# Eight-head attention with residual, then single-head attention, both after group normalisation

A Trainium2 kernel in raw Bass, and a series of changes to it. Each change is traced through the code, then its result is given.

The kernel first splits the weights into high and low float32r parts, then runs eight-head attention over eight batches, then a single-head attention over the result, each fed by a group normalisation. In the eight-head part, `U` = 32 units of 256 query columns are pipelined over a step `s`: the tensor engine fills a two-slot PSUM ring `slot` with projections and scores, the Vector engine takes maxima, reciprocals and low parts, the Scalar engine takes exponentials and high parts, and GpSimd normalises `probs`. The normalised tiles are transposed through `turn` into `pt_hi` and `pt_lo` and multiplied with `vt` into `mix`, whose two partition halves are summed into `o_mid`, one 64-partition half per head. Each pair of heads is then split into `o_hi` and `o_lo` for the output projection. Every engine runs its own in-order program, and hand-written semaphore counts, scaled by the batch `b`, order the reuse of buffers between engines.

## The inputs

The reference program's inputs, by name, type and shape:

~~~text
x: float32 [8, 512, 32, 32]
L0_conv_gn_w: float32 [512]
L0_conv_gn_b: float32 [512]
L0_conv_qkv_w: float32 [1536, 512]
L0_conv_out_w: float32 [512, 512]
L0_conv_out_b: float32 [512]
L1_conv_gn_scale: float32 [512]
L1_conv_gn_bias: float32 [512]
L1_conv_wq: float32 [512, 512]
L1_conv_bq: float32 [512]
L1_conv_wk: float32 [512, 512]
L1_conv_bk: float32 [512]
L1_conv_wv: float32 [512, 512]
L1_conv_bv: float32 [512]
L1_conv_wp: float32 [512, 512]
L1_conv_bp: float32 [512]
~~~

## The kernel

This version passes the check below. Parts that the changes do not touch are left out, as marked.

~~~python
from contextlib import ExitStack
import concourse.bass as bass
from concourse import mybir
ALU = mybir.AluOpType
ACT = mybir.ActivationFunctionType
F32 = mybir.dt.float32
F32R = mybir.dt.float32r
AX_X = mybir.AxisListType.X
P = 128
B, C, N = 8, 512, 1024
KT = C // P
JT = N // P
HEADS, HD = 8, 64
PAIRS = HEADS // 2
QU = 256
TILES = QU // P
UNITS = N // QU
HALF = 512
TURNS = JT // 2
PROBS = 4
SCALE = float(C) ** -0.5
EPS0, EPS1 = 1e-5, 1e-6
GROUPS = 32
V_GNW, V_GNB, V_OB, V_GS, V_GB, V_BQ, V_BK, V_BV, V_BP = range(9)
W_QK, W_V, W_O, W_Q1, W_K1, W_P1, W_V1 = 0, 8, 12, 16, 20, 24, 28
CHUNKS = W_Q1
def f(ap):
    return ap.bitcast(F32)
def wait(eng, sem, value):
    if isinstance(value, int) and value <= 0:
        return
    eng.wait_ge(sem, value)
def wait_apart(eng, sem, value, passed):
    eng.wait_ge(sem, value)
    eng.sem_inc(passed, 1)
# ... lines 36 to 52 left out
    def slot(self, it):
        return self.pos[it] % 2
    def full(self, b, it):
        return b * self.per_full + (len(self.pre) + self.pos[it] + 1)
    def act_done(self, b, it):
        return b * self.per_act + (self.pre_act[-1] + self.act[self.pos[it] + 1])
    def dve_done(self, b, it):
        return b * self.per_dve + (self.pre_dve[-1] + self.dve[self.pos[it] + 1])
    def act_before(self, b):
        return b * self.per_act + self.pre_act[-1]
    def dve_before(self, b):
        return b * self.per_dve + self.pre_dve[-1]
# ... lines 65 to 84 left out
def split_weights(nc, x, w_in, v_in, t_in, scratch, w_m_dram, vecs, tables, b2, norm, n_hi, n_lo):
    with ExitStack() as ctx:
        def sb(name, shape, dt=F32):
            return ctx.enter_context(nc.sbuf_tensor(name, shape, dt))
        def sem(name):
            return ctx.enter_context(nc.semaphore(name))
# ... lines 91 to 97 left out
        prod = ctx.enter_context(nc.psum_tensor("w_prod", [P, KT, HALF], F32))
        bias = ctx.enter_context(nc.psum_tensor("w_bias", [P, HALF], F32))
        group = ctx.enter_context(nc.psum_tensor("first_group", [P, 2, HALF], F32))
# ... lines 101 to 111 left out
            def load(g):
                sp.dma_start(raw[:, g % 2], w_in[:, 4 * g:4 * g + 4, :]).then_inc(loaded[g % 2], 16)
            def store(g):
                sp.wait_ge(lo_done, g + 1)
                sp.dma_start(scratch[:, 4 * g:4 * g + 4], f(both[:, g % 2])).then_inc(stored[g % 2], 16)
# ... lines 117 to 134 left out
        def _(act):
            def hi(g):
                act.wait_ge(loaded[g % 2], 16 * (g // 2 + 1))
                if g >= 2:
                    act.wait_ge(stored[g % 2], 16 * (g // 2))
                nc.scalar.activation(both[:, g % 2, :, 0, :], raw[:, g % 2], ACT.Copy).then_inc(hi_done, 1)
            hi(0)
            hi(1)
# ... lines 143 to 146 left out
            act.wait_ge(prod_done, 1)
            nc.scalar.activation(w_m[:], prod[:, :, :], ACT.Copy).then_inc(prod_copied, 1)
        @block.vector
        def _(dve):
# ... lines 151 to 168 left out
            dve.wait_ge(bias_done, 1)
            nc.vector.tensor_tensor(b2[:], bias[:, 0:KT], vecs[:, V_BP, :], ALU.add).then_inc(b2_done, 1)
            dve.wait_ge(b2_done, 1)
        @block.tensor
# ... lines 173 to 187 left out
        @block.gpsimd
        def _(pool):
            pool.wait_ge(small_in, 32)
            norm.power(pool, group_read, 2)
            for ct in range(KT):
                norm.tile_lo(pool, 0, ct, first_x[:, ct], n_hi[:, ct], n_lo[:, ct])
class Norm:
    CHAIN = 6
# ... lines 196 to 216 left out
    def half_stats(self, ct, k, x):
        self.nc.vector.bn_stats(self.stats[:, ct, k, :], x[:, k * HALF:(k + 1) * HALF]).then_inc(self.halves, 1)
    def join_halves(self, dve, n, ct):
        v = self.nc.vector
# ... lines 221 to 226 left out
    def mean_matmul(self, pe, n, out):
        pe.wait_ge(self.tiles, n * KT + KT)
        return self.nc.tensor.matmul(out, self.averager, self.mv[:, :, 0], start=True, stop=True)
    def after_means(self, dve, n, psum, released, released_count):
# ... lines 231 to 237 left out
        dve.wait_ge(self.chain, n * self.CHAIN + 2)
        v.tensor_tensor(self.var[:], self.var[:], self.mv[:, :, 1], ALU.add).then_inc(self.chain, 1)
    def var_matmul(self, pe, n, out):
        pe.wait_ge(self.chain, n * self.CHAIN + 3)
        return self.nc.tensor.matmul(out, self.averager, self.var[:], start=True, stop=True)
    def after_vars(self, second, psum, released):
        self.nc.vector.tensor_scalar(self.vareps[:], psum, self.affine[second][2], None, ALU.add).then_inc(released, 1)
    def power(self, pool, released, released_count):
        pool.wait_ge(released, released_count)
        self.nc.gpsimd.tensor_tensor(self.rstd[:], self.vareps[:], self.minus_half, ALU.pow
                                     ).then_inc(self.rstd_ready, 1)
# ... lines 249 to 261 left out
    def tile_mid(self, dve, n, ct, x):
        dve.wait_ge(self.chain, n * self.CHAIN + 6)
        dve.wait_ge(self.hi_done, n * KT + (ct + 1))
        self.nc.vector.tensor_scalar(x, x, self.a[:, ct:ct + 1], self.b[:, ct:ct + 1], ALU.mult, ALU.add
                                     ).then_inc(self.mid_done, 1)
    def tile_lo(self, pool, n, ct, x, hi, out):
        pool.wait_ge(self.mid_done, n * KT + (ct + 1))
        self.nc.gpsimd.tensor_tensor(out, x, f(hi), ALU.subtract).then_inc(self.lo_done, 1)
def three(nc, out, w_hi, w_lo, m_hi, m_lo, first, last):
    nc.tensor.matmul(out, w_hi, m_hi, start=first, stop=False)
    nc.tensor.matmul(out, w_hi, m_lo, start=False, stop=False)
    return nc.tensor.matmul(out, w_lo, m_hi, start=False, stop=last)
def attend_heads(nc, x, x1, scratch, vecs, ident, norm, n_hi, n_lo):
    with ExitStack() as ctx:
        def sb(name, shape, dt=F32):
            return ctx.enter_context(nc.sbuf_tensor(name, shape, dt))
        def sem(name):
            return ctx.enter_context(nc.semaphore(name))
        U = HEADS * UNITS
        TILES_KEPT = 6
        LAG = 2
        BEHIND = 3
# ... lines 284 to 286 left out
        q_st = sb("q_st", [P, 2, N], F32R)
        k_hi = sb("k_hi", [P, 2, N], F32R)
        k_lo = sb("k_lo", [P, 2, N], F32R)
        probs = sb("probs", [P, TILES_KEPT, N])
        pt_hi = sb("pt_hi", [P, TURNS, 2, QU], F32R)
        pt_lo = sb("pt_lo", [P, TURNS, 2, QU], F32R)
        side = sb("side", [P, N])
        o_mid = sb("o_mid", [P, 2, N])
        o_hi = sb("o_hi", [P, PAIRS, N], F32R)
        o_lo = sb("o_lo", [P, PAIRS, N], F32R)
        x_in = sb("x_in", [P, 2, N])
        neg_max = sb("neg_max", [P, TILES_KEPT])
        total = sb("total", [P, TILES_KEPT])
        inverse = sb("inverse", [P, TILES_KEPT])
        slot = ctx.enter_context(nc.psum_tensor("slot", [P, 2, 2 * HALF], F32))
        turn = ctx.enter_context(nc.psum_tensor("turn", [P, 2, 2, QU], F32))
        mix = ctx.enter_context(nc.psum_tensor("mix", [P, 2, HALF], F32))
# ... lines 304 to 317 left out
        inverse_ready = sem("inverse_ready")
        probs_ready = sem("probs_ready")
        turn_full = sem("turn_full")
        turn_hi = sem("turn_hi")
        turn_lo = sem("turn_lo")
        mixed = sem("mixed")
        mix_read = sem("mix_read")
        mix_added = sem("mix_added")
        pair_hi = sem("pair_hi")
        pair_lo = sem("pair_lo")
        STATS_AT, MEANS_AT, VARS_AT, COEF_AT, NORM_AT = 4, 22, 24, 25, 27
        def projected_at(s):
            if s >= U:
                return HEADS, s - U
            if s % 2 == 0 and s // UNITS + 1 < HEADS:
                return s // UNITS + 1, (s % UNITS) // 2
            return None
# ... lines 335 to 351 left out
        def x_count(b, k):
            return b * (8 * 2 * KT) + 16 * (k // 2 + 1)
        def x1_tile(m):
            return (4, 5, 2, 3)[m]
        block = ctx.enter_context(nc.Block())
        @block.sync
        def _(sp):
            def load_x(b, last, i):
                if last:
                    sp.wait_ge(y_stored[i], 16)
                source = x1[0] if last else x[b + 1]
                sp.dma_start(x_in[:, i % 2], source[i * P:(i + 1) * P, :]).then_inc(x_loaded[i % 2], 16)
            def load_qk(h):
                sp.dma_start(f(w_qk[:, h % 2].rearrange("p a k m -> p (a k m)")),
                             scratch[:, W_QK + h % HEADS].rearrange("p a n -> p (a n)")).then_inc(qk_loaded[h % 2], 16)
            def load_vo(c, chunk, loaded):
                sp.dma_start(f(w_vo[:, c]), scratch[:, chunk + c]).then_inc(loaded[c], 16)
            def k_hi_again(r, b, h, half):
                cols = slice(half * HALF, (half + 1) * HALF)
                sp.wait_ge(act_released, r.act_done(b, ("QK", h, half)) if h else 1 + half)
                sp.dma_start(f(k_hi[0:HD, h % 2, cols]), f(k_hi[HD:P, h % 2, cols])).then_inc(k_hi_twice, 16)
            for c in range(2):
                load_qk(c)
            for c in range(4):
                load_vo(c, W_V, v_loaded)
            for half in range(2):
                k_hi_again(ring, 0, 0, half)
            def body(b, last):
                r = ring_last if last else ring
                def store(m):
                    sp.wait_ge(dve_released, r.dve_done(b, ("OUT", m)))
                    sp.dma_start(x1[b, m * P:(m + 1) * P, :], probs[:, x1_tile(m), :]).then_inc(y_stored[m], 16)
                if isinstance(b, int) and b == 0:
                    sp.wait_ge(slot_full, len(pre))
                else:
                    sp.wait_ge(slot_full, b * ring.per_full + (ring.full(0, ("QK", HEADS, 1)) - ring.per_full))
                load_qk(2)
                k_hi_again(r, b, 1, 0)
                for i in range(2):
                    sp.wait_ge(norm.lo_done, b * KT + (KT - 1 + i))
                    load_x(b, last, i)
                sp.wait_ge(slot_full, r.full(b, ("V", JT // 2 - 1)))
                for c in range(4):
                    load_vo(c, W_O, o_loaded)
                k_hi_again(r, b, 1, 1)
                sp.wait_ge(slot_full, r.full(b, ("QK", 1, 1)))
                load_qk(3)
                for h in range(4, HEADS + 2):
                    for half in range(2):
                        k_hi_again(r, b, h - 2, half)
                    if h < HEADS or not last:
                        sp.wait_ge(slot_full, r.full(b, ("QK", h - 2, 1)))
                        load_qk(h)
                    if h in (4, 5):
                        i = h - 2
                        sp.wait_ge(norm.tiles, b * KT + (KT + i - 1))
                        load_x(b, last, i)
                    if h in (6, 7):
                        i = h - 6
                        sp.wait_ge(norm.tiles, b * KT + (2 * KT - 1 + i))
                        load_x(b, last, i)
                for i in range(2, KT):
                    sp.wait_ge(norm.lo_done, b * KT + (KT + i - 1))
                    load_x(b, last, i)
                for m in range(KT):
                    if m == 2 and not last:
                        for half in range(2):
                            k_hi_again(r, b, HEADS, half)
                    sp.wait_ge(turn_full, b * (TURNS * U) + TURNS * (U - (2 if m < 2 else 0)))
                    sp.dma_start(probs[:, x1_tile(m), :], x[b, m * P:(m + 1) * P, :]).then_inc(r_loaded[m], 16)
                for m in range(KT):
                    if not last:
                        sp.wait_ge(slot_full, r.full(b, ("OUT", m)))
                        load_vo(m, W_V, v_loaded)
                    if m >= 1:
                        store(m - 1)
                store(KT - 1)
# ... lines 429 to 432 left out
        def _(pe):
            def project_qk(r, b, h, half, kts):
# ... lines 435 to 437 left out
                for kt in kts:
                    if kt == 0 and half == 0:
                        pe.wait_ge(qk_loaded[h % 2], b * (8 * HEADS) + 16 * (h // 2 + 1))
                    if kt == 0 and h:
                        r.wait_free(pe, act_released, dve_released, b, item)
                    if h % HEADS == 0 and half == 0:
                        pe.wait_ge(norm.lo_done, (b + (h // HEADS)) * KT + (kt + 1))
                    mm = three(nc, slot[:, at, 0:HALF], w_qk[:, h % 2, 0, kt], w_qk[:, h % 2, 1, kt],
                               n_hi[:, kt, cols], n_lo[:, kt, cols], kt == 0, kt == KT - 1)
                if kt == KT - 1:
                    mm.then_inc(slot_full, 1)
            pe.wait_ge(zeroed, 1)
            for half in range(2):
                project_qk(ring, 0, 0, half, range(KT))
            def body(b, last):
                r = ring_last if last else ring
                def project_v(i):
                    r.wait_free(pe, act_released, dve_released, b, ("V", i))
                    for kt in range(KT):
                        if i == 0:
                            pe.wait_ge(v_loaded[kt], b * 16 + 16)
                        for jj in range(2):
                            js = slice((2 * i + jj) * P, (2 * i + jj + 1) * P)
                            mm = three(nc, slot[:, r.slot(("V", i)), jj * HALF:(jj + 1) * HALF],
                                       n_hi[:, kt, js], n_lo[:, kt, js],
                                       w_vo[:, kt, 0, :], w_vo[:, kt, 1, :], kt == 0, kt == KT - 1)
                    mm.then_inc(slot_full, 1)
                def scores(u, t):
                    h = u // UNITS
# ... lines 467 to 469 left out
                        pe.wait_ge(act_released, r.act_before(b))
                        pe.wait_ge(dve_released, r.dve_before(b))
                    elif u % UNITS == 0 and t == 0:
                        pe.wait_ge(act_released, r.act_done(b, ("QK", h, 1)))
                        pe.wait_ge(dve_released, r.dve_done(b, ("QK", h, 1)))
                    if u % UNITS == 0 and t == 0:
                        pe.wait_ge(k_hi_twice, b * (16 * 2 * HEADS) + 16 * (2 * h + 2))
                    for half in range(2):
                        cols = slice(half * HALF, (half + 1) * HALF)
                        out = slot[:, r.slot(("S", u, t)), cols]
                        nc.tensor.matmul(out, q_st[:, h % 2, at:at + P], k_hi[:, h % 2, cols], start=True, stop=False)
                        mm = nc.tensor.matmul(out, q_st[:, h % 2, at:at + P], k_lo[:, h % 2, cols],
                                              start=False, stop=True)
                    mm.then_inc(slot_full, 1)
                def turn_item(u, a):
                    if a == 0:
                        pe.wait_ge(probs_ready, b * (TILES * U) + TILES * (u + 1))
                    wait(pe, turn_lo, b * (TURNS * U) + (TURNS * u + a - 1))
                    for jj in range(2):
                        for t in range(TILES):
# ... lines 490 to 493 left out
                def mix_item(k):
                    u, a = k // TURNS, k % TURNS
                    pe.wait_ge(turn_lo, b * (TURNS * U) + (k + 1))
                    if k == 0:
                        pe.wait_ge(dve_released, r.dve_done(b, ("V", JT // 2 - 1)))
                    if a == 0:
                        wait(pe, mix_read, b * U + (u - 1))
                    for n, part in enumerate((pt_hi, pt_lo)):
                        for jj in range(2):
                            mm = nc.tensor.matmul(mix[:, u % 2, 0:QU], vt[:, 2 * a + jj, u // UNITS, :], part[:, a, jj, :],
                                                  start=(n == 0 and a + jj == 0),
                                                  stop=(n == 1 and a == TURNS - 1 and jj == 1))
                    mm.then_inc(mixed, 1)
                def project_out(m, pairs):
# ... lines 508 to 511 left out
                    for kt in pairs:
                        if m == 0:
                            pe.wait_ge(pair_lo, b * PAIRS + (kt + 1))
                        for half in range(2):
                            cols = slice(half * HALF, (half + 1) * HALF)
                            mm = three(nc, slot[:, r.slot(("OUT", m)), cols], w[:, 0, kt], w[:, 1, kt],
                                       o_hi[:, kt, cols], o_lo[:, kt, cols], kt == 0, kt == PAIRS - 1)
                    if PAIRS - 1 in pairs:
                        mm.then_inc(slot_full, 1)
                def group_stats(s, product):
                    r.wait_free(pe, act_released, dve_released, b, ("GN", s))
                    product(pe, b + 1, slot[:, r.slot(("GN", s)), 0:KT]).then_inc(slot_full, 1)
                for s in range(U + LAG):
                    part = projected_at(s)
# ... lines 526 to 555 left out
        def _(act):
            def qk_hi(r, b, h, half):
                at = r.slot(("QK", h, half)) if h else half
                act.wait_ge(slot_full, r.full(b, ("QK", h, half)) if h else 1 + half)
                cols = slice(half * HALF, (half + 1) * HALF)
                nc.scalar.activation(q_st[0:HD, h % 2, cols], slot[0:HD, at, 0:HALF], ACT.Copy, scale=SCALE
                                     ).then_inc(q_hi_ready, 1)
                nc.scalar.activation(k_hi[HD:P, h % 2, cols], slot[HD:P, at, 0:HALF], ACT.Copy).then_inc(act_released, 1)
            for half in range(2):
                qk_hi(ring, 0, 0, half)
            def body(b, last):
                r = ring_last if last else ring
                def v_hi(i):
                    act.wait_ge(slot_full, r.full(b, ("V", i)))
                    for jj in range(2):
                        src = slot[:, r.slot(("V", i)), jj * HALF:(jj + 1) * HALF].rearrange("p (g e d) -> p g e d", g=PAIRS, e=2)
                        dst = vt[:, 2 * i + jj].rearrange("p (g e) (w d) -> p g (e w) d", e=2, w=2)[:, :, 0:4:3]
                        done = nc.scalar.activation(dst, src, ACT.Copy)
                    done.then_inc(act_released, 1)
                def exponentials(u, t):
                    i = TILES * u + t
                    act.wait_ge(max_ready, b * (TILES * U) + (i + 1))
                    wait(act, turn_full, b * (TURNS * U) + TURNS * (u - 2))
                    k = i % TILES_KEPT
                    for m in range(KT):
                        if i == x1_tile(m):
                            wait(act, y_stored[m], b * 16)
                    nc.scalar.activation(probs[:, k, :], slot[:, r.slot(("S", u, t)), :], ACT.Exp,
                                         bias=neg_max[:, k:k + 1], accum_out=total[:, k:k + 1]).then_inc(act_released, 1)
                def turn_his(u, a):
                    act.wait_ge(turn_full, b * (TURNS * U) + (TURNS * u + a + 1))
                    wait(act, mixed, b * (TURNS * U) + (TURNS * (u - 1) + a + 1))
                    nc.scalar.activation(pt_hi[:, a], turn[:, a % 2], ACT.Copy).then_inc(turn_hi, 1)
                def sides(u):
                    odd = (u // UNITS) % 2
                    own, other = (slice(HD, P), slice(0, HD)) if odd else (slice(0, HD), slice(HD, P))
                    at = (u % UNITS) * QU
                    g = u // (2 * UNITS)
                    act.wait_ge(mixed, b * (TURNS * U) + TURNS * (u + 1))
                    wait(act, mix_added, b * (PAIRS * UNITS) + (UNITS * (g - 1) + u % UNITS + 1))
                    nc.scalar.activation(side[own, at:at + QU], mix[other, u % 2, 0:QU], ACT.Copy)
                    if u % (2 * UNITS) == 0:
                        wait(act, pair_lo, b * PAIRS + (g - 1))
                    nc.scalar.activation(o_mid[own, g % 2, at:at + QU], mix[own, u % 2, 0:QU], ACT.Copy
                                         ).then_inc(mix_read, 1)
                def pair_his(u):
                    g = u // (2 * UNITS)
                    act.wait_ge(mix_added, b * (PAIRS * UNITS) + UNITS * (g + 1))
                    nc.scalar.activation(o_hi[:, g, :], o_mid[:, g % 2], ACT.Copy).then_inc(pair_hi, 1)
                for s in range(U + LAG + 2):
                    turned = LAG <= s < U + LAG
                    part = projected_at(s) if s < U + (0 if last else LAG) else None
                    if turned:
                        turn_his(s - LAG, 0)
                    if LAG < s <= U:
                        exponentials(s - 1, 1)
                    if turned:
                        turn_his(s - LAG, 1)
                    if s < U and part:
                        exponentials(s, 0)
                    if turned:
                        turn_his(s - LAG, 2)
                    if 0 <= s - LAG - 1 < U:
# ... lines 619 to 621 left out
                    if turned and s >= U:
                        turn_his(s - LAG, 3)
                    if part:
                        qk_hi(r, b, *part)
                    if turned and s < U:
                        turn_his(s - LAG, 3)
                    if s < LAG:
                        exponentials(s, 1)
                        v_hi(2 * s)
                        v_hi(2 * s + 1)
                    if s >= LAG + 1 and (s - LAG - 1) % (2 * UNITS) == 2 * UNITS - 1:
                        pair_his(s - LAG - 1)
                    if NORM_AT <= s < NORM_AT + KT:
# ... lines 635 to 639 left out
        def _(dve):
            nc.vector.memset(f(k_lo[HD:P, :, :]), 0.0).then_inc(zeroed, 1)
            def qk_lo(r, b, h, half):
                at = r.slot(("QK", h, half)) if h else half
                dve.wait_ge(q_hi_ready, b * (2 * HEADS) + (2 * h + half + 1))
                s = slot[:, at, 0:HALF]
                cols = slice(half * HALF, (half + 1) * HALF)
                nc.vector.scalar_tensor_tensor(q_st[HD:P, h % 2, cols], s[0:HD], SCALE, f(q_st[0:HD, h % 2, cols]),
                                               ALU.mult, ALU.subtract)
                dve.wait_ge(act_released, r.act_done(b, ("QK", h, half)) if h else 1 + half)
                nc.vector.tensor_tensor(k_lo[0:HD, h % 2, cols], s[HD:P], f(k_hi[HD:P, h % 2, cols]), ALU.subtract
                                        ).then_inc(dve_released, 1)
            for half in range(2):
                qk_lo(ring, 0, 0, half)
            def body(b, last):
                r = ring_last if last else ring
                def v_lo(i):
                    dve.wait_ge(act_released, r.act_done(b, ("V", i)))
                    for jj in range(2):
                        src = slot[:, r.slot(("V", i)), jj * HALF:(jj + 1) * HALF].rearrange("p (g e d) -> p g e d", g=PAIRS, e=2)
                        heads = vt[:, 2 * i + jj].rearrange("p (g e) (w d) -> p g (e w) d", e=2, w=2)
                        done = nc.vector.tensor_tensor(heads[:, :, 1:3], src, f(heads[:, :, 0:4:3]), ALU.subtract)
                    done.then_inc(dve_released, 1)
                def maxima(u, t):
                    k = (TILES * u + t) % TILES_KEPT
                    dve.wait_ge(slot_full, r.full(b, ("S", u, t)))
                    nc.vector.tensor_reduce(neg_max[:, k:k + 1], slot[:, r.slot(("S", u, t)), :], AX_X, ALU.max,
                                            negate=True).then_inc(max_ready, 1)
                def inverses(u, t):
                    k = (TILES * u + t) % TILES_KEPT
                    dve.wait_ge(act_released, r.act_done(b, ("S", u, t)))
                    nc.vector.reciprocal(inverse[:, k:k + 1], total[:, k:k + 1]).then_inc(inverse_ready, 1)
                def turn_los(u, a):
                    dve.wait_ge(turn_hi, b * (TURNS * U) + (TURNS * u + a + 1))
                    nc.vector.tensor_tensor(pt_lo[:, a], turn[:, a % 2], f(pt_hi[:, a]), ALU.subtract).then_inc(turn_lo, 1)
                def residual(m):
                    dve.wait_ge(slot_full, r.full(b, ("OUT", m)))
                    dve.wait_ge(r_loaded[m], b * 16 + 16)
                    y = probs[:, x1_tile(m), :]
                    nc.vector.scalar_tensor_tensor(y, slot[:, r.slot(("OUT", m)), :], vecs[:, V_OB, m:m + 1], y,
                                                   ALU.add, ALU.add).then_inc(dve_released, 1)
                for s in range(U + LAG + 2):
                    turned = LAG <= s < U + LAG
                    part = projected_at(s) if s < U + (0 if last else LAG) else None
                    if turned:
                        turn_los(s - LAG, 0)
                    if LAG < s <= U:
                        inverses(s - 1, 1)
                    if s < U:
                        maxima(s, 0)
                    if turned:
                        turn_los(s - LAG, 1)
                        if s < U and part:
                            inverses(s, 0)
                        turn_los(s - LAG, 2)
                    if s < U and not (part and turned):
                        inverses(s, 0)
                    if LAG <= s < U and not part:
                        maxima(s, 1)
                    if turned and s >= U:
                        turn_los(s - LAG, 3)
                    if part:
                        qk_lo(r, b, *part)
                    if turned and s < U:
                        turn_los(s - LAG, 3)
                    if LAG <= s < U and part:
                        maxima(s, 1)
                    if s < LAG:
                        maxima(s, 1)
                        inverses(s, 1)
                        v_lo(2 * s)
                        v_lo(2 * s + 1)
                    if STATS_AT <= s <= STATS_AT + 4 * KT and s % 2 == 0:
# ... lines 713 to 718 left out
                    if s == MEANS_AT:
                        dve.wait_ge(slot_full, r.full(b, ("GN", s)))
                        norm.after_means(dve, b + 1, slot[:, r.slot(("GN", s)), 0:KT], dve_released,
                                         r.dve_done(b, ("GN", s)))
                    if s == VARS_AT:
                        dve.wait_ge(slot_full, r.full(b, ("GN", s)))
                        norm.after_vars(int(last), slot[:, r.slot(("GN", s)), 0:KT], dve_released)
                    if s == COEF_AT:
# ... lines 727 to 733 left out
        def _(pool):
            def body(b, last):
                r = ring_last if last else ring
                def normalise(u, t):
                    k = (TILES * u + t) % TILES_KEPT
                    wait_apart(pool, inverse_ready, b * (TILES * U) + (TILES * u + t + 1), scale_passed)
                    nc.gpsimd.tensor_scalar(probs[:, k, :], probs[:, k, :], inverse[:, k:k + 1], 1.0,
                                            ALU.mult, ALU.mult).then_inc(probs_ready, 1)
                def add_sides(u):
                    g = u // (2 * UNITS)
                    at = (u % UNITS) * QU
                    mid = o_mid[:, g % 2, at:at + QU]
                    pool.wait_ge(mix_read, b * U + (u + 1))
                    nc.gpsimd.tensor_tensor(mid, mid, side[:, at:at + QU], ALU.add).then_inc(mix_added, 1)
                def pair_los(u):
                    g = u // (2 * UNITS)
                    pool.wait_ge(pair_hi, b * PAIRS + (g + 1))
                    nc.gpsimd.tensor_tensor(o_lo[:, g, :], o_mid[:, g % 2], f(o_hi[:, g, :]), ALU.subtract
                                            ).then_inc(pair_lo, 1)
                for s in range(U + LAG + 2):
                    if LAG < s <= U:
                        normalise(s - 1, 1)
                    if s < U:
                        normalise(s, 0)
                    if s < LAG:
                        normalise(s, 1)
                    if 0 <= s - LAG - 1 < U and (s - LAG - 1) // UNITS % 2:
                        add_sides(s - LAG - 1)
                    if s >= LAG + 1 and (s - LAG - 1) % (2 * UNITS) == 2 * UNITS - 1:
                        pair_los(s - LAG - 1)
                    if s == VARS_AT:
                        norm.power(pool, dve_released, r.dve_done(b, ("GN", s)))
                    if NORM_AT <= s < NORM_AT + KT:
                        ct = s - NORM_AT
                        norm.tile_lo(pool, b + 1, ct, x_in[:, ct % 2], n_hi[:, ct], n_lo[:, ct])
            over_batches(pool, body)
def attend_single(nc, x1, out, w_in, w_m_dram, vecs, b2, ident, norm, n_hi, n_lo):
    with ExitStack() as ctx:
        def sb(name, shape, dt=F32):
            return ctx.enter_context(nc.sbuf_tensor(name, shape, dt))
        def sem(name):
            return ctx.enter_context(nc.semaphore(name))
# ... lines 776 to 793 left out
        slot = ctx.enter_context(nc.psum_tensor("slot1", [P, 2, 2 * HALF], F32))
        turn = ctx.enter_context(nc.psum_tensor("turn1", [P, 2, 2, QU], F32))
        mix = ctx.enter_context(nc.psum_tensor("mix1", [P, 2, HALF], F32))
# ... lines 797 to 815 left out
        U = UNITS
        MEANS_AT, VARS_AT = 1, 2
# ... lines 818 to 831 left out
        def x_count(b, k):
            return b * (8 * 2 * KT) + 16 * (k // 2 + 1)
        chunks = [(w, kt) for w in (w_k, w_q, w_m) for kt in range(KT)]
        STAGED = PROBS * N // HALF
        def staged(i):
            i %= STAGED
            return probs[:, i // 2, (i % 2) * HALF:(i % 2 + 1) * HALF]
        block = ctx.enter_context(nc.Block())
        @block.sync
        def _(sp):
            def load_x(b, i):
                sp.dma_start(x_in[:, i % 2], x1[b, i * P:(i + 1) * P, :]).then_inc(x_loaded[i % 2], 16)
# ... lines 844 to 848 left out
            def body(b, last):
                def residual(u):
                    wait(sp, y_stored[u % 2], b * 32 + 16 * (u // 2))
                    sp.dma_start(y[:, u % 2], x1[b, :, u * QU:(u + 1) * QU].rearrange("(k p) n -> p k n", p=P)
                                 ).then_inc(y_loaded[u % 2], 16)
                def store(u):
                    sp.wait_ge(mix_added, b * (KT * U) + KT * (u + 1))
                    sp.dma_start(out[b, :, u * QU:(u + 1) * QU].rearrange("(k p) n -> p k n", p=P), y[:, u % 2]
                                 ).then_inc(y_stored[u % 2], 16)
                if not last:
                    for i in range(2):
                        sp.wait_ge(norm.lo_done, b * KT + (B * KT + KT - 1 + i))
                        load_x(b + 1, i)
                residual(0)
                residual(1)
                if not last:
                    for i in range(2, 4):
                        sp.wait_ge(norm.tiles, b * KT + (B * KT + KT + i - 1))
                        load_x(b + 1, i)
                    for i in range(2):
                        sp.wait_ge(norm.tiles, b * KT + (B * KT + 2 * KT - 1 + i))
                        load_x(b + 1, i)
                store(0)
                residual(2)
                store(1)
                residual(3)
                if not last:
                    for i in range(2, 4):
                        sp.wait_ge(norm.lo_done, b * KT + (B * KT + KT + i - 1))
                        load_x(b + 1, i)
                store(2)
                store(3)
# ... lines 881 to 884 left out
        def _(pe):
            def project_k(r, b, m, n):
# ... lines 887 to 894 left out
                for kt in range(KT):
# ... lines 896 to 899 left out
                    for half in range(2):
                        cols = slice(half * HALF, (half + 1) * HALF)
                        mm = three(nc, slot[:, at, cols], w_k[:, kt, 0, ms], w_k[:, kt, 1, ms],
                                   n_hi[:, kt, cols], n_lo[:, kt, cols], kt == 0, kt == KT - 1)
                mm.then_inc(slot_full, 1)
            for m in range(KT):
                project_k(ring, 0, m, 0)
            def body(b, last):
                r = ring_last if last else ring
                def project_v(i):
                    r.wait_free(pe, act_released, dve_released, b, ("V", i))
                    for jj in range(2):
                        js = slice((2 * i + jj) * P, (2 * i + jj + 1) * P)
                        for kt in range(KT):
                            mm = three(nc, slot[:, r.slot(("V", i)), jj * HALF:(jj + 1) * HALF],
                                       n_hi[:, kt, js], n_lo[:, kt, js], w_m[:, kt, 0, :], w_m[:, kt, 1, :],
                                       kt == 0, kt == KT - 1)
                    mm.then_inc(slot_full, 1)
                def project_q(u):
                    r.wait_free(pe, act_released, dve_released, b, ("Q", u))
                    cols = slice(u * QU, (u + 1) * QU)
                    for m in range(KT):
                        for kt in range(KT):
                            ms = slice(m * P, (m + 1) * P)
                            mm = three(nc, slot[:, r.slot(("Q", u)), m * QU:(m + 1) * QU],
                                       w_q[:, kt, 0, ms], w_q[:, kt, 1, ms],
                                       n_hi[:, kt, cols], n_lo[:, kt, cols], kt == 0, kt == KT - 1)
                    mm.then_inc(slot_full, 1)
                def scores(u, t, half):
                    if half == 0:
# ... lines 930 to 961 left out
                def group_stats(s, product):
                    r.wait_free(pe, act_released, dve_released, b, ("GN", s))
                    product(pe, b + (B + 1), slot[:, r.slot(("GN", s)), 0:KT]).then_inc(slot_full, 1)
# ... lines 965 to 1009 left out
            def body(b, last):
                r = ring_last if last else ring
                def v_his(i):
                    act.wait_ge(slot_full, r.full(b, ("V", i)))
                    nc.scalar.activation(v_hi[:, 2 * i:2 * i + 2].rearrange("p j c -> p (j c)"),
                                         slot[:, r.slot(("V", i)), :], ACT.Copy).then_inc(act_released, 1)
                def q_his(u):
                    act.wait_ge(slot_full, r.full(b, ("Q", u)))
                    for m in range(KT):
                        done = nc.scalar.activation(q_hi[:, m], slot[:, r.slot(("Q", u)), m * QU:(m + 1) * QU],
                                                    ACT.Identity, bias=vecs[:, V_BQ, m:m + 1])
                    done.then_inc(act_released, 1)
                def exponentials(u, t):
                    k = (TILES * u + t) % PROBS
                    act.wait_ge(max_ready, b * (TILES * U) + (TILES * u + t + 1))
                    wait(act, turn_full, b * (TURNS * U) + TURNS * (u - 1))
                    nc.scalar.activation(probs[:, k, :], slot[:, r.slot(("S", u, t)), :], ACT.Exp, scale=SCALE,
                                         bias=neg_max[:, k:k + 1], accum_out=total[:, k:k + 1]).then_inc(act_released, 1)
                def turn_his(u, a):
                    act.wait_ge(turn_full, b * (TURNS * U) + (TURNS * u + a + 1))
                    if a == 0:
                        wait(act, mix_full, b * (KT * U) + KT * u)
                    nc.scalar.activation(pt_hi[:, 2 * a:2 * a + 2, :], turn[:, a % 2], ACT.Copy).then_inc(turn_hi, 1)
                def next_norm(ct):
                    act.wait_ge(x_loaded[ct % 2], x_count(b, KT + ct))
                    norm.tile_hi(act, b + (B + 1), ct, x_in[:, ct % 2], n_hi[:, ct])
                q_his(0)
                v_his(0)
                v_his(1)
                for s in range(U):
                    if s >= 1:
                        turn_his(s - 1, 0)
                        turn_his(s - 1, 1)
                    if s >= 1:
                        turn_his(s - 1, 2)
                    exponentials(s, 0)
                    if s >= 1:
                        turn_his(s - 1, 3)
                    if not last and s == U - 1:
                        next_norm(2)
                        next_norm(3)
                    exponentials(s, 1)
                    if s + 1 < U:
                        q_his(s + 1)
                    if s == 0:
                        v_his(2)
                        v_his(3)
                    if not last and s == U - 2:
                        next_norm(0)
                        next_norm(1)
                for a in range(TURNS):
                    turn_his(U - 1, a)
                    if not last:
                        k_his(r, b, a, b + 1)
# ... lines 1064 to 1095 left out
                def maxima(u, t):
                    k = (TILES * u + t) % PROBS
                    n = b * (TILES * U) + (TILES * u + t + 1)
                    dve.wait_ge(slot_full, r.full(b, ("S", u, t)))
                    nc.vector.tensor_reduce(neg_raw[:, k:k + 1], slot[:, r.slot(("S", u, t)), :], AX_X, ALU.max,
                                            negate=True).then_inc(raw_ready, 1)
                    dve.wait_ge(raw_ready, n)
                    nc.vector.tensor_scalar(neg_max[:, k:k + 1], neg_raw[:, k:k + 1], SCALE, None, ALU.mult
                                            ).then_inc(max_ready, 1)
                def inverses(u, t):
                    k = (TILES * u + t) % PROBS
                    dve.wait_ge(act_released, r.act_done(b, ("S", u, t)))
                    nc.vector.reciprocal(inverse[:, k:k + 1], total[:, k:k + 1]).then_inc(inverse_ready, 1)
                def turn_los(u, a):
                    dve.wait_ge(turn_hi, b * (TURNS * U) + (TURNS * u + a + 1))
                    nc.vector.tensor_tensor(pt_lo[:, 2 * a:2 * a + 2, :], turn[:, a % 2],
                                            f(pt_hi[:, 2 * a:2 * a + 2, :]), ALU.subtract).then_inc(turn_lo, 1)
# ... lines 1113 to 1172 left out
            def body(b, last):
                r = ring_last if last else ring
                def normalise(s, t):
                    k = (TILES * s + t) % PROBS
                    wait_apart(pool, inverse_ready, b * (TILES * U) + (TILES * s + t + 1), scale_passed)
                    nc.gpsimd.tensor_scalar(probs[:, k, :], probs[:, k, :], inverse[:, k:k + 1], 1.0,
                                            ALU.mult, ALU.mult).then_inc(probs_ready, 1)
                def next_norm(ct):
                    norm.tile_lo(pool, b + (B + 1), ct, x_in[:, ct % 2], n_hi[:, ct], n_lo[:, ct])
                for s in range(U):
                    normalise(s, 0)
                    if not last and s == U - 1:
                        next_norm(2)
                        next_norm(3)
                    normalise(s, 1)
                    if not last and s == VARS_AT:
                        norm.power(pool, dve_released, r.dve_done(b, ("GN", s)))
                    if not last and s == U - 2:
                        next_norm(0)
                        next_norm(1)
            over_batches(pool, body)
def two_attentions(nc, x, w_in, v_in, t_in, out):
    x1 = nc.dram_tensor("x1", (B, C, N), F32, kind="Internal").ap()
    scratch = nc.dram_tensor("w_split_dram", (P, CHUNKS, 2, HALF), F32, kind="Internal").ap()
    w_m_dram = nc.dram_tensor("w_m_dram", (P, KT, C), F32, kind="Internal").ap()
    with ExitStack() as ctx:
        def sb(name, shape, dt=F32):
            return ctx.enter_context(nc.sbuf_tensor(name, shape, dt))
        def sem(name):
            return ctx.enter_context(nc.semaphore(name))
# ... lines 1203 to 1213 left out
def kernel(**inputs):
# ... lines 1215 to 1217 left out
    def host(name):
        return np.asarray(inputs[name])
    def contraction_first(wt):
        return wt.reshape(KT, P, -1).transpose(1, 0, 2)
# ... lines 1222 to 1237 left out
    for name, a in (("x", x), ("w_in", w_in), ("v_in", v_in), ("t_in", t_in)):
        arrays[name] = np.ascontiguousarray(a)
        args.append(nc.dram_tensor(name, a.shape, mybir.dt.from_np(a.dtype), kind="ExternalInput").ap())
    out = nc.dram_tensor("out", (B, C, N), F32, kind="ExternalOutput").ap()
# ... lines 1242 to 1245 left out
~~~

## The check

Each version is built for the chip and then run in the instruction-level simulator with its race detector on. The run must end, and the outputs must be finite and agree with the reference within bounds. A version can fail by a data race (a PSUM bank conflict among them), a semaphore race, a deadlock, NaN or inf, wrong values, a read of memory that it has not written, or a refusal by the build. The simulator fills memory that was never written with NaN and refuses most reads of bytes that still belong to an earlier tile.

## Change 1, to the kernel above

~~~diff
--- before.py
+++ after.py
@@ -290,7 +290,7 @@
         probs = sb("probs", [P, TILES_KEPT, N])
         pt_hi = sb("pt_hi", [P, TURNS, 2, QU], F32R)
         pt_lo = sb("pt_lo", [P, TURNS, 2, QU], F32R)
-        side = sb("side", [P, N])
+        side = sb("side", [P, 2, QU])
         o_mid = sb("o_mid", [P, 2, N])
         o_hi = sb("o_hi", [P, PAIRS, N], F32R)
         o_lo = sb("o_lo", [P, PAIRS, N], F32R)
@@ -321,7 +321,7 @@
         turn_hi = sem("turn_hi")
         turn_lo = sem("turn_lo")
         mixed = sem("mixed")
-        mix_read = sem("mix_read")
+        side_ready = sem("side_ready")
         mix_added = sem("mix_added")
         pair_hi = sem("pair_hi")
         pair_lo = sem("pair_lo")
@@ -497,7 +497,7 @@
                     if k == 0:
                         pe.wait_ge(dve_released, r.dve_done(b, ("V", JT // 2 - 1)))
                     if a == 0:
-                        wait(pe, mix_read, b * U + (u - 1))
+                        wait(pe, mix_added, b * U + (u - 1))
                     for n, part in enumerate((pt_hi, pt_lo)):
                         for jj in range(2):
                             mm = nc.tensor.matmul(mix[:, u % 2, 0:QU], vt[:, 2 * a + jj, u // UNITS, :], part[:, a, jj, :],
@@ -588,19 +588,13 @@
                     nc.scalar.activation(pt_hi[:, a], turn[:, a % 2], ACT.Copy).then_inc(turn_hi, 1)
                 def sides(u):
                     odd = (u // UNITS) % 2
-                    own, other = (slice(HD, P), slice(0, HD)) if odd else (slice(0, HD), slice(HD, P))
-                    at = (u % UNITS) * QU
-                    g = u // (2 * UNITS)
+                    to, frm = (slice(HD, P), slice(0, HD)) if odd else (slice(0, HD), slice(HD, P))
                     act.wait_ge(mixed, b * (TURNS * U) + TURNS * (u + 1))
-                    wait(act, mix_added, b * (PAIRS * UNITS) + (UNITS * (g - 1) + u % UNITS + 1))
-                    nc.scalar.activation(side[own, at:at + QU], mix[other, u % 2, 0:QU], ACT.Copy)
-                    if u % (2 * UNITS) == 0:
-                        wait(act, pair_lo, b * PAIRS + (g - 1))
-                    nc.scalar.activation(o_mid[own, g % 2, at:at + QU], mix[own, u % 2, 0:QU], ACT.Copy
-                                         ).then_inc(mix_read, 1)
+                    wait(act, mix_added, b * U + (u - 1))
+                    nc.scalar.activation(side[to, u % 2, :], mix[frm, u % 2, 0:QU], ACT.Copy).then_inc(side_ready, 1)
                 def pair_his(u):
                     g = u // (2 * UNITS)
-                    act.wait_ge(mix_added, b * (PAIRS * UNITS) + UNITS * (g + 1))
+                    act.wait_ge(mix_added, b * U + (u + 1))
                     nc.scalar.activation(o_hi[:, g, :], o_mid[:, g % 2], ACT.Copy).then_inc(pair_hi, 1)
                 for s in range(U + LAG + 2):
                     turned = LAG <= s < U + LAG
@@ -672,6 +666,15 @@
                 def turn_los(u, a):
                     dve.wait_ge(turn_hi, b * (TURNS * U) + (TURNS * u + a + 1))
                     nc.vector.tensor_tensor(pt_lo[:, a], turn[:, a % 2], f(pt_hi[:, a]), ALU.subtract).then_inc(turn_lo, 1)
+                def add_sides(u):
+                    own = slice(HD, P) if (u // UNITS) % 2 else slice(0, HD)
+                    at = (u % UNITS) * QU
+                    dve.wait_ge(side_ready, b * U + (u + 1))
+                    g = u // (2 * UNITS)
+                    if u % (2 * UNITS) == 0:
+                        wait(dve, pair_lo, b * PAIRS + (g - 1))
+                    nc.vector.tensor_tensor(o_mid[own, g % 2, at:at + QU], mix[own, u % 2, 0:QU], side[own, u % 2, :], ALU.add
+                                            ).then_inc(mix_added, 1)
                 def residual(m):
                     dve.wait_ge(slot_full, r.full(b, ("OUT", m)))
                     dve.wait_ge(r_loaded[m], b * 16 + 16)
@@ -692,6 +695,8 @@
                         if s < U and part:
                             inverses(s, 0)
                         turn_los(s - LAG, 2)
+                    if 0 <= s - LAG - 1 < U:
+                        add_sides(s - LAG - 1)
                     if s < U and not (part and turned):
                         inverses(s, 0)
                     if LAG <= s < U and not part:
@@ -739,12 +744,6 @@
                     wait_apart(pool, inverse_ready, b * (TILES * U) + (TILES * u + t + 1), scale_passed)
                     nc.gpsimd.tensor_scalar(probs[:, k, :], probs[:, k, :], inverse[:, k:k + 1], 1.0,
                                             ALU.mult, ALU.mult).then_inc(probs_ready, 1)
-                def add_sides(u):
-                    g = u // (2 * UNITS)
-                    at = (u % UNITS) * QU
-                    mid = o_mid[:, g % 2, at:at + QU]
-                    pool.wait_ge(mix_read, b * U + (u + 1))
-                    nc.gpsimd.tensor_tensor(mid, mid, side[:, at:at + QU], ALU.add).then_inc(mix_added, 1)
                 def pair_los(u):
                     g = u // (2 * UNITS)
                     pool.wait_ge(pair_hi, b * PAIRS + (g + 1))
@@ -757,10 +756,8 @@
                         normalise(s, 0)
                     if s < LAG:
                         normalise(s, 1)
-                    if 0 <= s - LAG - 1 < U and (s - LAG - 1) // UNITS % 2:
-                        add_sides(s - LAG - 1)
-                    if s >= LAG + 1 and (s - LAG - 1) % (2 * UNITS) == 2 * UNITS - 1:
-                        pair_los(s - LAG - 1)
+                    if s >= LAG + 2 and (s - LAG - 2) % (2 * UNITS) == 2 * UNITS - 1:
+                        pair_los(s - LAG - 2)
                     if s == VARS_AT:
                         norm.power(pool, dve_released, r.dve_done(b, ("GN", s)))
                     if NORM_AT <= s < NORM_AT + KT:
~~~

This change moves `add_sides` from GpSimd to the Vector engine, which adds `mix` from PSUM to a two-slot `side` for each unit, and replaces `mix_read` with `side_ready` and a per-unit `mix_added`. Two things are to be checked: whether every `mix` and `side` slot is rewritten only after the `add_sides` that reads it, and whether `pair_his` and the later `pair_los` see a complete `o_mid`.

`mix[:, u % 2, 0:QU]` alternates between two banks. `sides(u)` waits for `mixed` at four per unit, copies the `frm` half into `side[to, u % 2, :]` and raises `side_ready`; `add_sides(u)` waits for that, reads the `own` half of both and raises `mix_added`. Both rewriters, `mix_item` at `a == 0` and `sides`, wait for `mix_added` at `b * U + (u - 1)`. The Vector queue adds units in order, so that count includes `add_sides(u - 2)`, the last reader of the slot; at unit 0 of a later batch it includes unit 30. `add_sides(u - 2)` stands in step u + 1, ahead of `turn_los(u, 0)` in step u + 2, which the mix needs anyway.

`pair_his(u)` runs at `u % 8 == 7` and waits for `b * U + (u + 1)`: eight sums, two halves by four column blocks, all of `o_mid[:, g % 2]`. `pair_los` follows `pair_hi`, one step later; step 35 still serves unit 31. The next writer waits for `pair_lo` at `g - 1`, which is pair g − 2, issued at step 8g − 5 against 8g + 3.

Verdict: it passes the check.

Result: the version passed the check.

## Change 2, to the kernel above

~~~diff
--- before.py
+++ after.py
@@ -600,7 +600,7 @@
                                          ).then_inc(mix_read, 1)
                 def pair_his(u):
                     g = u // (2 * UNITS)
-                    act.wait_ge(mix_added, b * (PAIRS * UNITS) + UNITS * (g + 1))
+                    act.wait_ge(mix_added, b * U + (u + 1))
                     nc.scalar.activation(o_hi[:, g, :], o_mid[:, g % 2], ACT.Copy).then_inc(pair_hi, 1)
                 for s in range(U + LAG + 2):
                     turned = LAG <= s < U + LAG
~~~

This change makes `pair_his` wait for `mix_added` to reach `b * U + (u + 1)` instead of a count of `UNITS` per pair. Two things are to be checked: whether the `add_sides` calls issued by then raise `mix_added` to exactly that count, and whether `pair_his` can pass its wait without depending on GpSimd work queued behind the `pair_hi` wait in `pair_los`.

GpSimd calls `add_sides` only where `(s - LAG - 1) // UNITS % 2` is 1, once for each of the four column blocks of a pair, because each call adds all 128 partitions. Of units 0–7 that selects units 4–7, at s = 7 to 10. In batch 0 `mix_added` therefore stands at 4 after step 10. `pair_his(7)`, at the end of the Scalar engine's step 10, now waits for `b * U + (u + 1)` = 8. The count is four short.

More increments would have to come from `add_sides(12)` at s = 15. But in step 10 GpSimd goes on from `add_sides(7)` to `pair_los(7)`, which waits for `pair_hi` at `b * PAIRS + (g + 1)` = 1. That increment is made by the activation in `pair_his(7)`, behind its own wait.

So the Scalar engine waits for `mix_added` from GpSimd, and GpSimd waits for `pair_hi` from the Scalar engine. `turn_his(9, 0)` in step 11 is never issued, `turn_los(9, 0)` on the Vector engine waits for `turn_hi` at 37, and everything stops.

Verdict: it deadlocks.

Result: the version deadlocked.

~~~text
DeadlockException: Deadlock detected!
simulate(): machine quiescent with 51 timeline(s) still parked — deadlock:
  core 0 I-10840: parked on SemWait { wait: SyncWait { sync_type: semaphore, id: 158, ant_name: Some("turn_hi"), wait_mode: sem_ge_imm, wait_value: Some(37), wait_reg: None }, receive_overhead_ns: 7 }
  core 0 I-10842: parked on DeviceAcquire { device: Engine { engine: DVE, component: WAIT_STAGE }, role: OTHER, parts: DeviceParts { mask: 65535, mode: 0 } }
  core 0 I-10844: parked on DeviceAcquire { device: Engine { engine: DVE, component: WAIT_STAGE }, role: OTHER, parts: DeviceParts { mask: 65535, mode: 0 } }
  core 0 I-10846: parked on DeviceAcquire { device: Engine { engine: DVE, component: WAIT_STAGE }, role: OTHER, parts: DeviceParts { mask: 65535, mode: 0 } }
[cut]
~~~

## Change 3, to the kernel above

~~~diff
--- before.py
+++ after.py
@@ -290,7 +290,7 @@
         probs = sb("probs", [P, TILES_KEPT, N])
         pt_hi = sb("pt_hi", [P, TURNS, 2, QU], F32R)
         pt_lo = sb("pt_lo", [P, TURNS, 2, QU], F32R)
-        side = sb("side", [P, N])
+        side = sb("side", [P, 2, QU])
         o_mid = sb("o_mid", [P, 2, N])
         o_hi = sb("o_hi", [P, PAIRS, N], F32R)
         o_lo = sb("o_lo", [P, PAIRS, N], F32R)
@@ -592,15 +592,15 @@
                     at = (u % UNITS) * QU
                     g = u // (2 * UNITS)
                     act.wait_ge(mixed, b * (TURNS * U) + TURNS * (u + 1))
-                    wait(act, mix_added, b * (PAIRS * UNITS) + (UNITS * (g - 1) + u % UNITS + 1))
-                    nc.scalar.activation(side[own, at:at + QU], mix[other, u % 2, 0:QU], ACT.Copy)
+                    wait(act, mix_added, b * U + (u - 1))
+                    nc.scalar.activation(side[own, u % 2, :], mix[other, u % 2, 0:QU], ACT.Copy)
                     if u % (2 * UNITS) == 0:
                         wait(act, pair_lo, b * PAIRS + (g - 1))
                     nc.scalar.activation(o_mid[own, g % 2, at:at + QU], mix[own, u % 2, 0:QU], ACT.Copy
                                          ).then_inc(mix_read, 1)
                 def pair_his(u):
                     g = u // (2 * UNITS)
-                    act.wait_ge(mix_added, b * (PAIRS * UNITS) + UNITS * (g + 1))
+                    act.wait_ge(mix_added, b * U + (u + 1))
                     nc.scalar.activation(o_hi[:, g, :], o_mid[:, g % 2], ACT.Copy).then_inc(pair_hi, 1)
                 for s in range(U + LAG + 2):
                     turned = LAG <= s < U + LAG
@@ -740,11 +740,11 @@
                     nc.gpsimd.tensor_scalar(probs[:, k, :], probs[:, k, :], inverse[:, k:k + 1], 1.0,
                                             ALU.mult, ALU.mult).then_inc(probs_ready, 1)
                 def add_sides(u):
-                    g = u // (2 * UNITS)
+                    own = slice(HD, P) if (u // UNITS) % 2 else slice(0, HD)
                     at = (u % UNITS) * QU
-                    mid = o_mid[:, g % 2, at:at + QU]
+                    mid = o_mid[own, (u // (2 * UNITS)) % 2, at:at + QU]
                     pool.wait_ge(mix_read, b * U + (u + 1))
-                    nc.gpsimd.tensor_tensor(mid, mid, side[:, at:at + QU], ALU.add).then_inc(mix_added, 1)
+                    nc.gpsimd.tensor_tensor(mid, mid, side[own, u % 2, :], ALU.add).then_inc(mix_added, 1)
                 def pair_los(u):
                     g = u // (2 * UNITS)
                     pool.wait_ge(pair_hi, b * PAIRS + (g + 1))
~~~

This change shrinks `side` to two unit slots, limits each `add_sides` to the `own` partitions, and makes the `mix_added` waits count units, leaving the GpSimd loop's call condition as it was. Two things are to be checked: whether `mix_added` reaches the counts that `sides` and `pair_his` await, and whether every unit's `side` slot is added into `o_mid` before it is overwritten.

GpSimd still calls `add_sides` under `(s - LAG - 1) // UNITS % 2`, which selects units 4–7, 12–15, 20–23 and 28–31: sixteen a batch, the first being unit 4 at s = 7. `sides(u)` now waits for `mix_added` at `b * U + (u - 1)`. In batch 0, units 0 and 1 give −1 and 0, which `wait` skips. Unit 2 gives 1.

The first increment of `mix_added` belongs to `add_sides(4)`, which waits for `mix_read` at `b * U + (u + 1)` = 5. Each `sides` raises `mix_read` once, in its last activation. Units 0 and 1 bring it to 2; the third increment stands behind the wait in `sides(2)`, on an in-order queue. So `sides(2)` waits for `add_sides(4)`, and `add_sides(4)` waits for `sides(2)`, `sides(3)` and `sides(4)`. The circle is closed.

The second place fails too, but later: the selected units all have `own` = `slice(HD, P)`, so the even heads' `side` slots are never added, and `pair_his(7)` awaits 8 against 4 calls. Execution stops at unit 2, before either.

Verdict: it deadlocks.

Result: the version deadlocked.

~~~text
DeadlockException: Deadlock detected!
simulate(): machine quiescent with 54 timeline(s) still parked — deadlock:
  core 0 I-1069: parked on DeviceAcquire { device: Engine { engine: PE, component: WAIT_STAGE }, role: OTHER, parts: DeviceParts { mask: 65535, mode: 0 } }
  core 0 I-1069: parked on SemWait { wait: SyncWait { sync_type: semaphore, id: 150, ant_name: Some("act_released"), wait_mode: sem_ge_imm, wait_value: Some(20), wait_reg: None }, receive_overhead_ns: 29 }
  core 0 I-1070: parked on DeviceAcquire { device: Engine { engine: PE, component: WAIT_STAGE }, role: OTHER, parts: DeviceParts { mask: 65535, mode: 0 } }
  core 0 I-1071: parked on DeviceAcquire { device: Engine { engine: PE, component: WAIT_STAGE }, role: OTHER, parts: DeviceParts { mask: 65535, mode: 0 } }
[cut]
~~~
